# A change to a kernel

A Trainium2 kernel in Tile. Each change is traced through the code before it is run; then its result is given, and at the end why.

## The inputs

From the reference program:

~~~python
kernel_name = 'mk_recurrent_d1_jaxref_r4_2a51d3'
~~~

The reference program's inputs, by name, type and shape:

~~~text
L0_attn_x: float32 [8, 512, 512]
L0_attn_Wq: float32 [512, 256]
L0_attn_Wk: float32 [512, 256]
L0_attn_Wkg1: float32 [512, 16]
L0_attn_Wkg2: float32 [16, 256]
L0_attn_bkg2: float32 [256]
L0_attn_Wv: float32 [512, 512]
L0_attn_Wg: float32 [512, 512]
L0_attn_bg: float32 [512]
L0_attn_Wo: float32 [512, 512]
L0_attn_ln1_w: float32 [512]
L0_attn_ln2_w: float32 [512]
L0_attn_W1: float32 [512, 1408]
L0_attn_W3: float32 [512, 1408]
L0_attn_W2: float32 [1408, 512]
L0_ffn_U: float32 [8, 512, 64]
L0_ffn_V: float32 [8, 64, 512]
L0_ffn_W1: float32 [512, 512]
L0_ffn_b1: float32 [512]
L0_ffn_W2: float32 [512, 8]
L0_ffn_b2: float32 [8]
~~~

## The kernel

This version passes the check below. Parts that the changes do not touch are left out, as marked.

~~~python
import math
from contextlib import ExitStack
import numpy as np
import concourse.bass as bass
import concourse.tile as tile
from concourse import mybir
from concourse.bass import ds
from concourse._compat import with_exitstack
F32 = mybir.dt.float32
F32R = mybir.dt.float32r
BF16 = mybir.dt.bfloat16
I32 = mybir.dt.int32
# ... lines 13 to 15 left out
PSUM = bass.MemoryType.PSUM
DRAM = bass.MemoryType.DRAM
P = 128
NB = 8
L = 512
D = 512
NCH = NB * L // P
NBLK = NCH // 2
KC = D // P
DQ = 256
NH = 16
HD = 32
NR = 16
NE = 8
FF = 1408
NF = FF // P
# ... lines 32 to 43 left out
):
# ... lines 45 to 64 left out
    const = ctx.enter_context(tc.tile_pool(name="const", bufs=1))
# ... lines 66 to 69 left out
    mask, ln2 = cb[:, :P], cb[:, P + DQ :]
# ... lines 71 to 78 left out
    flag = const.tile([1, 1], F32, name="flag")
    flag_i = const.tile([1, 1], I32, name="flag_i")
    def run(sch):
        sch.sort(key=lambda e: e[0])
        with tc.manual_schedule():
            for _, fn in sch:
                fn()
    w2ctx = ExitStack()
    w2p = w2ctx.enter_context(tc.tile_pool(name="w2p", bufs=1, side="right", reuse_waits="tile"))
# ... lines 88 to 91 left out
    def load_w2(sch, t, step, pl):
# ... lines 93 to 97 left out
        def dma():
            r["raw"] = pl.tile([P, D], F32, tag="raw", name="raw", bufs=4)
            sync.dma_start(out=r["raw"], in_=src[k * P : (k + 1) * P, :])
        def scale():
            if sc is not None:
                dve.tensor_scalar(r["raw"], r["raw"], sc[:, k : k + 1], None, ALU.mult)
# ... lines 104 to 113 left out
            dve.tensor_tensor(lo, r["raw"], hi.bitcast(F32), ALU.subtract)
        sch.append((t, dma))
        for d, fn in ((13.8, scale), (19.2, mean), (19.5, center), (21.2, lambda: act.copy(hi, r["raw"])), (23.3, split)):
# ... lines 117 to 119 left out
    a2 = p1.enter_context(tc.tile_pool(name="a2", bufs=2))
    psT = p1.enter_context(tc.tile_pool(name="psT", bufs=2, space=PSUM))
    psM = p1.enter_context(tc.tile_pool(name="psM", bufs=4, space=PSUM))
    psS = p1.enter_context(tc.tile_pool(name="psS", bufs=2, space=PSUM))
    T1 = 25.45
    def bank(pl, name):
        return pl.tile([P, 512], F32, tag="b", name=name)
# ... lines 127 to 138 left out
    def weight_ops(sch):
        raws = {}
        def dma(src, w, k, tag):
            def go():
                if tag == "rr":
                    if k % 2 == 0:
                        raws["rr"] = a2.tile([P, 2, 512], F32, tag=tag, name="raw", bufs=1)
                    r = raws["rr"][:, k % 2]
                else:
                    r = a2.tile([P, 512], F32, tag=tag, name="raw", bufs=4 if tag == "raw" else 2)
# ... lines 149 to 153 left out
        def lo(w, k):
            return lambda: dve.tensor_tensor(w[1][:, k], raws[id(w), k], w[0][:, k].bitcast(F32), ALU.subtract)
        def lo_f1(w, k):
            e = pool if k > 1 else dve
            return lambda: e.tensor_tensor(w[1][:, k], raws[id(w), k], w[0][:, k].bitcast(F32), ALU.subtract)
# ... lines 159 to 164 left out
        def qk_lo(w, k):
            def go():
                for q, sc in ((0, ln1), (1, ln1k)):
                    c = slice(q * DQ, (q + 1) * DQ)
                    dve.scalar_tensor_tensor(w[1][:, k, c], raws[id(w), k][:, c], sc[:, k : k + 1],
                                             w[0][:, k, c].bitcast(F32), ALU.mult, ALU.subtract)
            return go
        for src, w, tags, td, th, tl, fh, fl in (
            (F1, F1w, ("raw",) * 4, -29.0, (-14.2, -14.1, -13.0, -12.8), (-13.0, -12.4, -12.9, -12.75), hi, lo_f1),
            (Wqk, QKw, ("va", "va", "rr", "rr"), -28.4, (0.5, 1.9, 3.3, 3.6), (1.1, 2.5, 3.65, 3.8), qk_hi, qk_lo),
            (VT, Vw, ("vh", "vh", "vl", "vl"), -20.0, (5.0, 7.0, 7.1, 7.2), (7.145, 7.146, 7.18, 7.2), hi, lo),
            (Ur, Uw, ("raw",) * 4, -6.0, (T1 + 4.0, T1 + 5.2, T1 + 6.6, T1 + 7.4), (T1 + 4.6, T1 + 5.8, T1 + 7.2, T1 + 8.0), hi, lo),
        ):
            for k in range(KC):
                sch.append((td + 0.1 * k, dma(src, w, k, tags[k])))
                sch.append((th[k], fh(w, k)))
                sch.append((tl[k], fl(w, k)))
# ... lines 182 to 185 left out
        def g1l():
            dve.tensor_tensor(g1st[:, :, :, 1, :], b3(g1raw), g1st[:, :, :, 0, :].bitcast(F32), ALU.subtract)
        def f2s():
            act.copy(f2st[:, :, 0, :], f2raw)
            dve.tensor_tensor(f2st[:, :, 1, :], f2raw, f2st[:, :, 0, :].bitcast(F32), ALU.subtract)
            act.copy(g2st, g2raw[:96])
            dve.tensor_tensor(g2st[64:96], g2raw[64:96], g2st[64:96].bitcast(F32), ALU.subtract)
        sch.append((-29.4, lambda: sync.dma_start(out=ca, in_=pk_a)))
        sch.append((-28.5, lambda: sync.dma_start(out=cc, in_=pk_c)))
        sch.append((-18.0, lambda: sync.dma_start(out=cb, in_=pk_b)))
        sch.append((-7.0, lambda: dve.tensor_scalar(ln1k, ln1, KSCALE, None, ALU.mult)))
        sch.append((-0.9, lambda: act.copy(ones2, ones[:2, :96])))
        sch.append((-14.5, g1s))
        sch.append((-13.1, g1l))
        sch.append((-1.0, f2s))
    def ffn_block(sch, b, B):
# ... lines 202 to 204 left out
        def at(o, fn, o_end=None, o_beg=None, o_b1=None):
            if end and o_end is not None:
                o = o_end
            if b == 0 and o_beg is not None:
                o = o_beg
            if b == 1 and o_b1 is not None:
                o = o_b1 - T1
            sch.append((base + o, fn))
        r2b = r2_all[:, 2 * b : 2 * b + 2]
        def x_load():
            c["x"] = []
            for j in range(2):
# ... lines 217 to 219 left out
                c["x"].append(xt)
        def x_stats(js):
# ... lines 222 to 230 left out
            dve.tensor_scalar(c["ve"][:, s], c["mv"][:, s, 1], EPS, None, ALU.add)
# ... lines 232 to 234 left out
        def x_norm(js):
            for j in js:
                dve.tensor_scalar(c["x"][j], c["x"][j], c["mv"][:, j, 0:1], c["rs"][:, j : j + 1],
                                  ALU.subtract, ALU.mult)
        def x_ve():
# ... lines 240 to 242 left out
            dve.tensor_scalar(t, t, EPS, None, ALU.add)
# ... lines 244 to 248 left out
        def r2_lo():
            dve.tensor_tensor(c["r2s"][:, :, 1], r2b, c["r2s"][:, :, 0].bitcast(F32), ALU.subtract)
# ... lines 251 to 282 left out
        def trans(key, src, j):
            def go():
                pt = c[key, j] = bank(psT, "p" + key)
                s = c[src][j]
                for k in range(KC):
                    nc.tensor.transpose(pt[:, k * P : (k + 1) * P], s[:, k * P : (k + 1) * P], ident)
            return go
# ... lines 290 to 296 left out
        def x_lo(j):
            def go():
                s = slice(j * P, (j + 1) * P)
                dve.tensor_tensor(c["xl"][:, :, s], c["xT", j].rearrange("p (k t) -> p k t", k=KC),
                                  c["xh"][:, :, s].bitcast(F32), ALU.subtract)
            return go
        for j in range(2):
            at(-T1 + 15.95 + 0.44 * j, trans("xT", "x", j), None, -13.25 + 0.1 * j, 11.3 + 0.01 * j)
# ... lines 305 to 319 left out
        def z1l():
            dve.tensor_tensor(c["zs"][32:64], c["zf"][32:64], c["zs"][32:64].bitcast(F32), ALU.subtract)
# ... lines 322 to 325 left out
        for e in range(KC):
            def h_mm(e=e):
# ... lines 328 to 330 left out
                if e % 2 == 0:
                    c["ph"] = bank(psM, "ph")
# ... lines 333 to 336 left out
            def h_relu(e=e):
                c["hr", e] = a2.tile([P, 2 * P], F32, tag="hr", name="hr")
                act.activation(c["hr", e], c["ph", e], AF.Relu, bias=b1c[:, e : e + 1], scale=1.0)
            def h_hi(e=e):
                act.copy(c["hh"][:, e], c["hr", e])
            def h_lo(e=e):
                dve.tensor_tensor(c["hl"][:, e], c["hr", e], c["hh"][:, e].bitcast(F32), ALU.subtract)
# ... lines 344 to 352 left out
        def z_min():
            c["z"] = a2.tile([P, 2, 2, P], F32, name="z", bufs=1)
            for y in range(2):
                dve.tensor_scalar(c["z"][:, y].rearrange("p j t -> p (j t)"), c["pz"][:, y * 2 * P : (y + 1) * 2 * P],
                                  bkc[:, y : y + 1], 0.0, ALU.add, ALU.min)
        def z_abs():
            c["zt"] = a2.tile([P, 4, P], F32, tag="zt", name="zt", bufs=1)
            for y in range(2):
                act.activation(c["zt"][:, 2 * y : 2 * y + 2].rearrange("p j t -> p (j t)"),
                               c["pz"][:, y * 2 * P : (y + 1) * 2 * P], AF.Abs, bias=bkc[:, y : y + 1], scale=1.0)
        def z_exp():
            act.activation(c["zt"], c["zt"], AF.Exp, scale=-1.0)
        def z_g():
            z = c["z"] = c["z"].rearrange("p y j t -> p (y j) t")
            dve.tensor_tensor(z, z, c["zt"], ALU.subtract)
        def z_tot():
            z = c["z"]
            t = a2.tile([P, 4], F32, name="ztot", bufs=1)
            dve.tensor_reduce(t, z, AX.X, ALU.add)
            dve.scalar_tensor_tensor(z[:, :, 0], t, -0.5, z[:, :, 0], ALU.mult, ALU.add)
        def z_cum():
            c["cu"] = a2.tile([P, 4, P], F32, tag="zt", name="cu", bufs=1)
            for m in range(4):
                dve.tensor_tensor_scan(c["cu"][:, m], ones, c["z"][:, m], 0.0, ALU.mult, ALU.add)
# ... lines 377 to 384 left out
        def lg_mm():
            pl = c["pl"] = bank(psS, "pl")
            for k in range(KC):
                w = f2st[:, k].rearrange("p a e -> p (a e)")
                mm(pl[:16, : 2 * P], w, c["hh"][:, k], start=(k == 0), stop=False)
                mm(pl[:16, : 2 * P], w, c["hl"][:, k], start=False, stop=(k == KC - 1))
        def lg_copy():
            c["lg"] = a2.tile([16, 2 * P], F32, name="lg", bufs=1)
            act.copy(c["lg"], c["pl"][:16, : 2 * P])
# ... lines 394 to 400 left out
        def lg_max():
            l2 = c["l2"]
            al = c["al"] = a2.tile([P, 2, NE], F32, name="al")
            dve.tensor_tensor(al, l2[:, :, 0, :], l2[:, :, 1, :], ALU.add)
            dve.tensor_tensor(al, al, b2c[:, None, :].to_broadcast([P, 2, NE]), ALU.add)
            m = c["m"] = a2.tile([P, 2], F32, name="smx")
            dve.tensor_reduce(m, al, AX.X, ALU.max)
            dve.tensor_tensor(al, al, m[:, :, None].to_broadcast([P, 2, NE]), ALU.subtract)
        def lg_sum():
            al, m = c["al"], c["m"]
            dve.tensor_reduce(m, al, AX.X, ALU.add)
# ... lines 412 to 420 left out
        def qk_mm(a):
            ps = c["pqk", a] = bank(psM, "pqk")
# ... lines 423 to 427 left out
        def e_exp():
            for nm, sc in (("ep", 1.0 / 16.0), ("em", -1.0 / 16.0)):
                c[nm] = a2.tile([P, 2, 2, P], F32, name=nm, bufs=1)
                act.activation(c[nm].rearrange("p y j t -> p (y j) t"), c["cu"], AF.Exp, scale=sc)
# ... lines 432 to 442 left out
        def sp_1():
            c["rr"] = a2.tile([P, 2, 512], F32, tag="rr", name="rr", bufs=1)
            dve.tensor_tensor(c["rr"], qkv(), c["sp"][:, :, 0], ALU.subtract)
            dve.tensor_copy(c["sp"][:, :, 1], c["rr"])
        def sp_2():
            pool.tensor_tensor(c["sp"][:, :, 2], c["rr"], c["sp"][:, :, 1], ALU.subtract)
# ... lines 449 to 479 left out
        for j in range(2):
            def vx_mm(j=j):
                ps = c["pvx", j] = bank(psM, "pvx")
# ... lines 483 to 494 left out
            def v_lo(j=j):
                c["vl", j] = a2.tile([P, KC, P], F32R, tag="vl", name="vl")
                dve.tensor_tensor(c["vl", j], c["vT", j].rearrange("p (k t) -> p k t", k=KC),
                                  c["vh", j].bitcast(F32), ALU.subtract)
            def f_mm(j=j):
                ps = c["pf", j] = bank(psM, "pf")
# ... lines 501 to 511 left out
            at(T1 + 6.1 + 0.44 * j, trans("vT", "va", j), 21.2 + 0.01 * j)
# ... lines 513 to 518 left out
    sch, B = [], {}
# ... lines 520 to 524 left out
    def steepness():
# ... lines 526 to 529 left out
        dve.tensor_reduce(flag, pt[:1, :P], AX.X, ALU.min)
        dve.tensor_scalar(flag, flag, DECAY_MIN, None, ALU.is_lt)
        dve.tensor_tensor(ee_all, e_all[:, : NCH - 1], e_all[:, 1:], ALU.mult)
    sch.append(((NBLK - 1) * T1 + 27.0, steepness))
    def warm_up():
        z = a2.tile([P, 2 * P], F32, tag="hr", name="warm")
        dve.memset(z, 0.0)
        zb = z.bitcast(BF16)
        ps = bank(psM, "warm")
        for _ in range(12):
            mm(ps, zb[:, :P], zb, start=True, stop=True)
    sch.append((-30.0, warm_up))
    run(sch)
    p1.close()
    p3x = ExitStack()
    p3a = p3x.enter_context(tc.tile_pool(name="p3a", bufs=1, reuse_waits="tile"))
    p2 = ExitStack()
# ... lines 547 to 554 stand in the diff
    T2 = 12.8
    X = NCH * T2
    def gla_chunk(sch, i, C):
        c = C[i] = {}
        first = i % 4 == 0
        last = i % 4 == 3
        r2 = r2_all[:, i : i + 1]
        r2sq = r2sq_all[:, i : i + 1]
        base = i * T2
        v3 = lambda t: t.rearrange("p (h e) -> p h e", e=HD)
        def at(o, fn, o_end=None, o_pre=None):
            if i == NCH - 1 and o_end is not None:
                o = o_end
            if i == NCH - 2 and o_pre is not None:
                o = o_pre
            sch.append((base + o, fn))
        def load_x():
            c["xn"] = a2.tile([P, D], F32, tag="xn", name="xn", bufs=4)
            sync.dma_start(out=c["xn"], in_=xn_d[i])
        def load_s():
            c["ks"] = a2.tile([96, NE, 2, P], BF16, tag="ks", name="ks", bufs=2)
            c["qs"] = a2.tile([96, NE, 2, P], BF16, tag="qs", name="qs", bufs=2)
            v = sp_d[i // 2][i % 2].rearrange("s a (c h) y t -> s a c (h y t)", c=NR)
            for dst, a, slots in ((c["ks"], 1, KSLOT), (c["qs"], 0, QSLOT)):
                n = 0
                for s0, step, cnt in slots:
                    src = v[s0 : s0 + cnt, a] if step else v[s0 : s0 + 1, a].to_broadcast([cnt, NR, 2 * NE * P])
                    sync.dma_start(out=dst[n * NR : (n + cnt) * NR].rearrange("p h y t -> p (h y t)"), in_=src)
                    n += cnt
        def load_k():
            if not last:
                c["kt"] = a2.tile([P, DQ], F32, tag="kt", name="kt", bufs=2)
                sync.dma_start(out=c["kt"], in_=kt_d[i // 2][i % 2])
            if not first:
                c["qc"] = a2.tile([P, 2, P], F32, tag="qc", name="qc", bufs=2)
                sync.dma_start(out=c["qc"], in_=qc_d[i // 2][i % 2])
        at(-T2 + (-5.0 if i == 1 else 3.0), load_x)
        at(-T2 + 4.5, load_s)
        at(-T2 + 6.5, load_k)
        def trans(src):
            def go():
                c["pt"] = psT.tile([P, 512], F32, tag="b", name="pt")
                for k in range(KC):
                    nc.tensor.transpose(c["pt"][:, k * P : (k + 1) * P], c[src][:, k * P : (k + 1) * P], ident)
            return go
        def thi(key, bufs):
            def go():
                c[key + "h"] = a2.tile([P, KC, P], F32R, tag=key + "h", name=key + "h", bufs=bufs)
                act.copy(c[key + "h"], c["pt"].rearrange("p (k t) -> p k t", k=KC))
            return go
        def tlo(key, bufs):
            def go():
                c[key + "l"] = a2.tile([P, KC, P], F32R, tag=key + "l", name=key + "l", bufs=bufs)
                dve.tensor_tensor(c[key + "l"], c["pt"].rearrange("p (k t) -> p k t", k=KC),
                                  c[key + "h"].bitcast(F32), ALU.subtract)
            return go
        def proj(key, x, w):
            def go():
                ps = c[key] = psM.tile([P, 512], F32, tag="b", name=key)
# ... lines 614 to 616 left out
        at((6.3, 2.65, 4.85, 6.52, 6.55, 9.1)[min(i, 5)] - T2, trans("xn"))
        at((6.9, 3.22, 4.9, 6.53, 8.1, 9.6)[min(i, 5)] - T2, thi("x", 2))
        at((7.5, 3.23, 5.95, 6.9, 8.56, 10.6)[min(i, 5)] - T2, tlo("x", 2))
        at(0.0, proj("pv", "x", w2t["v"]))
        def v_a():
            c["v"] = a2.tile([P, D], F32, tag="v", name="v")
            act.activation(c["v"], c["pv"], AF.Copy, scale=r2sq)
        def v_b():
            c["vs"] = a2.tile([P, 3, D], BF16, tag="vs", name="vs", bufs=2)
            act.activation(c["vs"][:, 0], c["pv"], AF.Copy, scale=r2sq)
        def v_c():
            c["rv"] = a2.tile([P, D], F32, tag="rv", name="rv")
            dve.tensor_tensor(c["rv"], c["v"], c["vs"][:, 0], ALU.subtract)
# ... lines 630 to 633 left out
        at((4.0, 10.0, 8.1, 8.1, 10.15)[min(i, 4)], lambda: pool.tensor_tensor(c["vs"][:, 2], c["rv"], c["vs"][:, 1], ALU.subtract), 10.0)
        for y in range(2):
            def sc(y=y):
                ps = c["psc", y] = psC.tile([P, NE, P], F32, tag="b", name="psc")
# ... lines 638 to 643 left out
                c["at", y] = a2.tile([P, 3, NE, P], BF16, tag="at", name="at", bufs=3)
                act.copy(c["at", y][:, 0], c["am", y])
            def rr(y=y):
                (pool if i > 1 or (i, y) == (1, 0) else dve).tensor_tensor(c["am", y], c["am", y], c["at", y][:, 0], ALU.subtract)
            def a1(y=y):
                act.copy(c["at", y][:, 1], c["am", y])
            def a3(y=y):
                dve.tensor_tensor(c["at", y][:, 2], c["am", y], c["at", y][:, 1], ALU.subtract)
# ... lines 652 to 658 left out
        def g_a():
            c["gt"] = a2.tile([P, D], F32, tag="gt", name="gt", bufs=2)
            dve.scalar_tensor_tensor(c["gt"], c["pg"], r2, bgc, ALU.mult, ALU.add)
        at((8.53, 11.0, 6.95, 8.53)[min(i, 3)], g_a)
        at(11.9 if i else T2 + 7.15, lambda: act.activation(c["gt"], c["gt"], AF.Silu))
        if not last:
            def kvm():
                c["pk"] = psK.tile([P, 2, DQ], F32, tag="b", name="pk")
# ... lines 667 to 671 left out
            def kvs():
                if not first:
                    dve.tensor_tensor(c["kv"], c["kv"], C[i - 1]["Sn"], ALU.add)
            def kvn():
                c["Sn"] = a2.tile([P, 2, DQ], F32, tag="S", name="S", bufs=2)
                for y in range(2):
                    act.activation(c["Sn"][:, y], c["kv"][:, y], AF.Copy, scale=ee_all[:, i, y : y + 1])
            at(9.55, kvm)
            at(T2 + 0.9, kve)
            at(T2 + 1.5, kvs)
            at(T2 + (2.1, 6.06, 5.6, 2.1)[min(i, 3)], kvn)
        def inter():
            if not first:
                for y in range(2):
                    mm(c["po"][:, y, :, 0], c["qc"][:, y], C[i - 1]["Sn"][:, y].rearrange("p (h e) -> p h e", e=HD),
                       start=False, stop=True, skip_group_check=True)
        def av(y):
            def go():
                if y == 0:
                    c["po"] = psO.tile([P, 2, NE, 2, HD], F32, tag="b", name="po")
                a, vs = c["at", y], c["vs"]
                for hh in range(NE):
                    h = y * NE + hh
                    cs = slice(h * HD, (h + 1) * HD)
                    o = c["po"][:, y, hh]
# ... lines 697 to 699 left out
                for hh in range(NE):
                    cs = slice((y * NE + hh) * HD, (y * NE + hh + 1) * HD)
                    mm(c["po"][:, y, hh, 0], a[:, 0, hh], vs[:, 2, cs], start=False, stop=first and hh == NE - 1,
                       skip_group_check=True)
            return go
        at(T2 + 3.5, av(0), T2 + 1.0)
        at(T2 + 4.4, av(1), T2 + 1.9)
        at(T2 + 5.65, inter, T2 + 2.8)
        def n_o1():
            c["o1"] = a2.tile([P, 2, NE, HD], F32, tag="o1", name="o1")
            act.activation(c["o1"], c["po"][:, :, :, 1], AF.Copy, scale=r2)
        def n_oc():
            c["oc"] = a2.tile([P, D], F32, tag="oc", name="oc")
            dve.scalar_tensor_tensor(c["oc"].rearrange("p (y h e) -> p y h e", y=2, h=NE), c["po"][:, :, :, 0], r2, c["o1"],
                                     ALU.mult, ALU.add)
        def n_sq():
            c["sq"] = a2.tile([P, D], F32, tag="o1", name="sq")
            act.activation(c["sq"], c["oc"], AF.Square)
        def n_yg():
            c["yg"] = a2.tile([P, D], F32, tag="yg", name="yg")
            dve.tensor_tensor(c["yg"], c["oc"], c["gt"], ALU.mult)
        def n_vr():
            c["vr"] = a2.tile([P, NH], F32, tag="vr", name="vr", bufs=2)
            dve.tensor_reduce(c["vr"], v3(c["sq"]), AX.X, ALU.add)
            dve.tensor_scalar(c["vr"], c["vr"], 1.0 / HD, EPS, ALU.mult, ALU.add)
        def n_rs():
            c["rs"] = a2.tile([P, NH], F32, tag="rs", name="rs", bufs=2)
            pool.tensor_tensor(c["rs"], c["vr"], neghalf, ALU.pow)
        def n_y():
            c["y"] = c["yg"]
            pool.tensor_tensor(v3(c["y"]), v3(c["yg"]), c["rs"][:, :, None].to_broadcast([P, NH, HD]), ALU.mult)
        at(T2 + (6.55 if i else 4.45), n_o1, T2 + 3.7)
        at(T2 + (7.1 if i else 4.6), n_oc, T2 + 4.2)
        at(T2 + (8.0 if i else 5.915), n_sq, T2 + 4.8)
        at(T2 + (7.7 if i else 10.905), n_yg, T2 + 4.8)
# ... lines 735 to 743 stand in the diff
                c["x2"] = p3a.tile([P, D], F32, tag="mx", name="x2", bufs=2)
            else:
                c["x2"] = a2.tile([P, D], F32, tag="x2", name="x2")
            dve.tensor_tensor(c["x2"], c["pw"], c["xn"], ALU.add)
        def x2_store():
# ... lines 749 to 759 stand in the diff
    NSB = 4
    TA, TW = 9.1, 5.22
    TB = NF * (TA + TW)
    base3 = X + 17.5
    d2p = {}
    SLOT = {"A11": 2, "A12": 3, "A22": 1, "S1": 4, "S2": 5, "S3": 6, "S4": 7}
    HOME = {"A11": "wvh", "S2": "wvl", "A12": "wgh", "S3": "wgl", "A22": "woh", "S4": "wol"}
    ORDER = ("A11", "S2", "A12", "S3", "S1", "A22", "S4")
    BM = {"B22": 0, "B11": 1, "B21": 2, "T1": 3, "T2": 4, "T3": 5, "T4": 6}
    rows128 = lambda d, i: d[i * P : (i + 1) * P, :]
    S, Bm = [{} for _ in range(NSB)], {}
    def x_prep(sch, s, times, dS):
        c = S[s]
        c["R"] = {}
        def x_load(t):
            def go():
                c["mx", t] = p3a.tile([P, D], F32, tag="mx", name="mx", bufs=2)
                sync.dma_start(out=c["mx", t], in_=x2_d[8 * s + t])
            return go
        def x_sq(t):
            def go():
                c["ms", t] = p3a.tile([P, 1], F32, tag="ms", name="ms", bufs=2)
                if t % 4 not in c["R"]:
                    c["R"][t % 4] = p3a.tile([P, 8, 2, P], F32, tag="R", name="R", bufs=4)
                sq = c["R"][t % 4][:, 4:6].rearrange("p a b t -> p (a b t)")
                act.activation(sq, c["mx", t], AF.Square, accum_out=c["ms", t])
            return go
        def x_ms(t):
            return lambda: dve.tensor_scalar(c["ms", t], c["ms", t], 1.0 / D, EPS, ALU.mult, ALU.add)
        def x_r(t):
            return lambda: pool.tensor_tensor(c["ms", t], c["ms", t], neghalf[:, :1], ALU.pow)
        def x_n(t):
            return lambda: dve.tensor_scalar(c["mx", t], c["mx", t], c["ms", t], None, ALU.mult)
        def x_T(t):
            def go():
                pt = c["mpt", t] = (d2p["T"].tile([P, 512], F32, tag="T", name="mpt") if s else psT.tile([P, 512], F32, tag="b", name="mpt"))
                for k in range(KC):
                    nc.tensor.transpose(pt[:, k * P : (k + 1) * P], c["mx", t][:, k * P : (k + 1) * P], ident)
            return go
        def x_R(t):
            def go():
                r = c["R"][t % 4][:, 2:4] if t < 4 else c["R"][t % 4][:, 0:2]
                r = r.rearrange("p a b t -> p (a b) t")
                for k in range(KC):
                    act.activation(r[:, k], c["mpt", t][:, k * P : (k + 1) * P], AF.Copy, scale=ln2[:, k : k + 1])
            return go
        def x_S(p, n):
            def go():
                r = c["R"][p]
                o, a, b, op = ((4, 0, 1, ALU.add), (6, 2, 0, ALU.subtract), (5, 4, 2, ALU.subtract), (7, 3, 5, ALU.subtract))[n]
                dve.tensor_tensor(r[:, o], r[:, a], r[:, b], op)
            return go
        for n, t in enumerate((0, 4, 1, 5, 2, 6, 3, 7)):
            for u, fn in zip(times(n), (x_load(t), x_sq(t), x_ms(t), x_r(t), x_n(t), x_T(t), x_R(t))):
                sch.append((u, fn))
            if t > 3:
                for i, d in enumerate(dS):
                    sch.append((u + d, x_S(t - 4, i)))
    def a_conv(sch, s, m, p, th, tl, eng):
        c = S[s]
        r = lambda: c["R"][p][:, SLOT[m]]
        cs = slice(p * P, (p + 1) * P)
        def hi():
            if m not in c:
                pl, tag = (w2p, HOME[m]) if m in HOME else (p3a, "S1")
                c[m] = pl.tile([P, 2, 2, 512], F32R, tag=tag, name=m)
            act.copy(c[m][:, 0, :, cs], r())
        def lo():
            eng.tensor_tensor(c[m][:, 1, :, cs], r(), c[m][:, 0, :, cs].bitcast(F32), ALU.subtract)
        sch.append((th, hi))
        sch.append((tl, lo))
    def b_ops(sch, g, times):
# ... lines 832 to 845 stand in the diff
            dve.tensor_tensor(t[:, 2], w[:, 1], w[:, 0], ALU.subtract)
            dve.tensor_tensor(t[:, 1], w[:, 1], t[:, 0], ALU.subtract)
            dve.tensor_tensor(t[:, 3], w[:, 3], t[:, 1], ALU.subtract)
        def part(n):
            return (c["raw"][:, 1:], slice(0, 3)) if n == 0 else (c["t"], slice(3, 7))
        def hi(n):
            def go():
                if n == 0:
                    pl = d2p["d2"] if g % 2 else p3a
                    for j in "hl":
                        c[j] = pl.tile([P, 7, 2 * P], F32R, tag=f"b{j}{g % 2}", name=f"b{j}")
                src, s = part(n)
                act.copy(c["h"][:, s], src)
            return go
        def lo(n):
            def go():
                src, s = part(n)
                pool.tensor_tensor(c["l"][:, s], src, c["h"][:, s].bitcast(F32), ALU.subtract)
            return go
# ... lines 865 to 871 stand in the diff
                if a == "A11":
                    e["X"] = psK.tile([P, 512], F32, tag="b", name="X")
# ... lines 874 to 880 stand in the diff
                    ah, al = c[a][:, 0, k], c[a][:, 1, k]
                    mm(o, bh, ah, start=start and k == 0, stop=False, skip_group_check=True)
                    mm(o, bh, al, start=False, stop=False, skip_group_check=True)
# ... lines 884 to 890 stand in the diff
        def p1c():
            act.copy(tmp("P1"), e["X"])
        def u2():
            dve.tensor_tensor(tmp("U2"), e["P1"], e["Y"], ALU.add)
        def sa1():
            if f == 0:
                c["u"] = d2p["d2"].tile([P, NF, 2, 512], F32, tag="u", name="u")
            act.activation(u(0), e["X"], AF.Silu)
        def u3():
            dve.tensor_tensor(tmp("U3"), e["P1"], e["Y"], ALU.add)
        def c22():
            dve.tensor_tensor(e["U3"], e["U3"], e["Z"], ALU.add)
        def c21():
            dve.tensor_tensor(e["P1"], e["P1"], e["Y"], ALU.add)
        def sa2():
            act.activation(u(1), e["P1"], AF.Silu)
        def c12():
# ... lines 908 to 950 stand in the diff
            return go
        for o, fn in ((-TW, w_dma), (-3.6, w_hi), (-3.0, w_lo), (-TW + 0.1, u_hi(0)), (-TW + 0.2, u_lo(0)), (-2.5, u_hi(1)),
                      (-2.4, u_lo(1)), (0.0, wo(0)), (2.6, wo(1))):
            sch.append((t0 + o, fn))
    def f_ops(sch, s, t, tl, tw):
        c = S[s]
        i = 8 * s + t
        end = s == NSB - 1
        e = {}
        def f_load():
            if t % 2 == 0:
                c["fr"] = p3a.tile([P, 4, 512], F32, tag="R", name="fr", bufs=4)
            k = 2 * (t % 2)
            e["xg"], e["fg"] = c["fr"][:, k], c["fr"][:, k + 1]
            e["fx"] = p3a.tile([P, D], F32, tag="mx", name="fx", bufs=2)
            sync.dma_start(out=e["xg"], in_=x2_d[i])
            sync.dma_start(out=e["fg"], in_=f_d[i])
            sync.dma_start(out=e["fx"], in_=rows128(x_f, i))
        def f_silu():
            act.activation(e["fg"], e["fg"], AF.Silu)
        def f_mul():
            pool.tensor_tensor(e["xg"], e["xg"], e["fg"], ALU.mult)
            pool.tensor_tensor(e["xg"], e["xg"], e["fx"], ALU.add)
        def f_o():
            dve.tensor_tensor(e["fg"], c["po", t], e["fg"], ALU.mult)
        def f_s():
            (dve if end and t > 5 else pool).tensor_tensor(e["xg"], e["xg"], e["fg"], ALU.add)
        def f_st():
            sync.dma_start(out=rows128(out_f, i), in_=e["xg"])
        for u, fn in ((tl, f_load), (tl + 3.3, f_silu), (tl + 3.9, f_mul), (tw - 5.2 + 0.65 * (t + 1), f_o),
                      (tw - 4.6 + 0.65 * (t + 1), f_s), (tw - 3.0 + (1.25 if not end else 0.65) * (t + 1), f_st)):
# ... lines 982 to 1015 stand in the diff
    steep = nc.values_load(flag_i[0:1, 0:1], min_val=0, max_val=1)
    with tc.If(steep > 0):
        with ExitStack() as ps:
            exact_path(ps, tc, x, Wqk, Wkg1, Wkg2, bkg2, Wv, Wg, bg, Wo, W123, c_ind,
                       f_all, ident, ln1, ln1k, ln2, bd, neghalf, out)
def exact_path(ctx, tc, x, Wqk, Wkg1, Wkg2, bkg2, Wv, Wg, bg, Wo, W123, c_ind,
               f_all, ident, ln1, ln1k, ln2, bd, neghalf, out):
    nc = tc.nc
    sync, act, dve, pool, mm = nc.sync, nc.scalar, nc.vector, nc.gpsimd, nc.tensor.matmul
    wp = ctx.enter_context(tc.tile_pool(name="xw", bufs=1))
    sb = ctx.enter_context(tc.tile_pool(name="xs", bufs=1))
    tp = ctx.enter_context(tc.tile_pool(name="xt", bufs=2))
    psA = ctx.enter_context(tc.tile_pool(name="xpa", bufs=4, space=PSUM))
    psO = ctx.enter_context(tc.tile_pool(name="xpo", bufs=1, space=PSUM))
    def bank():
        return psA.tile([P, 512], F32, tag="b", name="xb")
    def load(src, n, scale, name):
        w = wp.tile([P, KC, n], F32, name=name)
        sync.dma_start(out=w, in_=src.rearrange("(k p) n -> p k n", p=P))
        if scale is not None:
            for k in range(KC):
                dve.tensor_scalar(w[:, k], w[:, k], scale[:, k : k + 1], None, ALU.mult)
# ... lines 1038 to 1053 left out
    w13 = wp.tile([P, 2, NF, KC, P], F32, name="xw13")
    w2 = wp.tile([P, NF, D], F32, name="xw2")
    for f in range(NF):
# ... lines 1057 to 1060 left out
    for k in range(KC):
        dve.tensor_scalar(w13[:, :, :, k], w13[:, :, :, k], ln2[:, k : k + 1], None, ALU.mult)
# ... lines 1063 to 1078 left out
    with tc.For_i(0, NB, 1) as b:
# ... lines 1080 to 1084 left out
        for t in range(4):
# ... lines 1086 to 1093 left out
            dve.tensor_scalar(r[:, 0:1], mv[:, 1:2], EPS, None, ALU.add)
# ... lines 1095 to 1097 left out
            dve.tensor_scalar(r[:, 1:2], r[:, 1:2], EPS, None, ALU.add)
            rsqrt(r[:, 1:2], 1)
            dve.tensor_scalar(xt, xt, mv[:, 0:1], r[:, 0:1], ALU.subtract, ALU.mult)
# ... lines 1101 to 1111 left out
        po = [psO.tile([P, 512], F32, tag=f"o{t}", name=f"xo{t}") for t in range(4)]
        for y in range(2):
# ... lines 1114 to 1120 left out
            dve.tensor_scalar(z, pz, bkc[:, y : y + 1], None, ALU.add)
            act.activation(aT, z, AF.Abs)
            act.activation(aT, aT, AF.Exp, scale=-1.0)
            act.activation(aT, aT, AF.Ln, bias=1.0)
            dve.scalar_tensor_tensor(aT, z, 0.0, aT, ALU.min, ALU.subtract)
            act.activation(aT, aT, AF.Exp, scale=1.0 / 16.0)
            for eh in range(2):
# ... lines 1128 to 1133 left out
                for el in range(NR):
# ... lines 1135 to 1140 left out
                    dve.tensor_tensor_scan(sc, aT, kv, 0.0, ALU.mult, ALU.add)
                    dve.tensor_tensor(sc, sc, qT, ALU.mult)
                    for t in range(4):
                        o = po[t].rearrange("p (y h e) -> p y h e", y=2, h=NE)[:, y, :, e]
# ... lines 1145 to 1147 left out
        for t in range(4):
# ... lines 1149 to 1152 left out
            dve.tensor_tensor(gt, pg, bgc, ALU.add)
            act.activation(gt, gt, AF.Silu)
            pv = po[t].rearrange("p (h e) -> p h e", e=HD)
            mu = tp.tile([P, NH], F32, name="xmu")
            dve.tensor_reduce(mu, pv, AX.X, ALU.add)
            dve.tensor_scalar(mu, mu, 1.0 / HD, None, ALU.mult)
            oc = tp.tile([P, NH, HD], F32, tag="kv", name="xoc")
            dve.tensor_tensor(oc, pv, mu[:, :, None].to_broadcast([P, NH, HD]), ALU.subtract)
            sq = tp.tile([P, NH, HD], F32, tag="sc", name="xsq")
            dve.tensor_tensor(sq, oc, oc, ALU.mult)
            dve.tensor_reduce(mu, sq, AX.X, ALU.add)
            dve.tensor_scalar(mu, mu, 1.0 / HD, EPS, ALU.mult, ALU.add)
# ... lines 1165 to 1173 left out
            dve.tensor_tensor(xs[:, t], pw, xs[:, t], ALU.add)
# ... lines 1175 to 1177 left out
            dve.tensor_scalar(ms, ms, 1.0 / D, EPS, ALU.mult, ALU.add)
# ... lines 1179 to 1182 left out
        for f in range(NF):
# ... lines 1184 to 1190 left out
            for t in range(4):
                mm(pm[t], u[:, t * P : (t + 1) * P], w2[:, f], start=(f == 0), stop=(f == NF - 1))
        for t in range(4):
# ... lines 1194 to 1200 left out
            dve.tensor_tensor(s, pm[t], s, ALU.add)
            dve.tensor_tensor(s, s, ft, ALU.mult)
            dve.tensor_tensor(s, s, xt, ALU.add)
            sync.dma_start(out=ob[rows, :], in_=s)
_CHP = np.arange(DQ).reshape(2, NE, NR).transpose(0, 2, 1).reshape(-1)
def _prepare(inputs):
# ... lines 1207 to 1218 left out
    w123 = [A(n).reshape(KC, P, NF, P).transpose(2, 1, 0, 3).reshape(NF, P, KC * P) for n in ("W3", "W1")]
    return {
# ... lines 1221 to 1229 left out
        "W123": np.concatenate(w123 + [A("W2").reshape(NF, P, D)], axis=2),
        "Ur": Fn("U").transpose(0, 2, 1).reshape(D, D),
        "VT": Fn("V").reshape(D, D).T,
# ... lines 1233 to 1235 left out
        "pk_c": np.concatenate([ones, np.tile(g2, (P // NR, 1)), bk.reshape(2, P).T, rows(Fn("b1")), rep(Fn("b2")),
# ... lines 1237 to 1239 left out
def kernel(**inputs):
# ... lines 1241 to 1245 left out
    for name, a in _prepare(inputs).items():
        a = np.ascontiguousarray(a)
        arrays[f"in_{name}_dram"] = a
        args.append(nc.dram_tensor(f"in_{name}_dram", a.shape, mybir.dt.from_np(a.dtype), kind="ExternalInput").ap())
    args.append(nc.dram_tensor("out_0_dram", (NB, L, D), F32, kind="ExternalOutput").ap())
# ... lines 1251 to 1254 left out
~~~

## The check

Each version is built for the chip and then run in the instruction-level simulator with its race detector on. The run must end, and the outputs must be finite and agree with the reference within bounds. A version can fail by a data race, a semaphore race, a deadlock, NaN or inf, wrong values, a read of memory that it has not written, or a refusal by the build. The simulator fills memory that was never written with NaN and refuses most reads of bytes that still belong to an earlier tile. Tile gives a tile its slot at its first write; tiles of one tag take their slots in the order in which the code first writes them, while other ready work may be reordered; a deadlock over slots is found when the kernel is built.

## Change 1, to the kernel above

~~~diff
--- before.py
+++ after.py
@@ -547,8 +547,8 @@
     a2 = p2.enter_context(tc.tile_pool(name="b2", bufs=1, reuse_waits="tile"))
     psK = p3x.enter_context(tc.tile_pool(name="qsK", bufs=1, space=PSUM, reuse_waits="tile"))
     psM = p3x.enter_context(tc.tile_pool(name="qsM", bufs=2, space=PSUM, reuse_waits="tile"))
+    psC = p3x.enter_context(tc.tile_pool(name="qsC", bufs=1, space=PSUM, reuse_waits="tile"))
     psT = p2.enter_context(tc.tile_pool(name="qsT", bufs=1, space=PSUM, reuse_waits="tile"))
-    psC = p2.enter_context(tc.tile_pool(name="qsC", bufs=1, space=PSUM, reuse_waits="tile"))
     psO = p2.enter_context(tc.tile_pool(name="qsO", bufs=1, space=PSUM, reuse_waits="tile"))
     bdv = bd.rearrange("p h e -> p (h e)")[:, None, :].to_broadcast([P, 2, DQ])
     maskb = mask[:, None, :].to_broadcast([P, NE, P])
@@ -735,9 +735,9 @@
         at(T2 + (8.55 if i else 5.955), n_vr, T2 + 5.4)
         at(T2 + (10.05 if i else 10.05), n_rs, T2 + 6.1)
         at(T2 + (10.1 if i else 10.91), n_y, T2 + 9.1)
-        at(2 * T2 + (6.0, 5.7, 5.7, 2.6)[min(i, 3)], trans("y"), T2 + 11.8, 2 * T2 + 3.6)
-        at(2 * T2 + (6.05, 6.0, 6.0, 3.8)[min(i, 3)], thi("y", 1), T2 + 12.3, 2 * T2 + 4.3)
-        at(2 * T2 + (6.1, 6.3, 6.3, 5.3)[min(i, 3)], tlo("y", 1), T2 + 12.8, 2 * T2 + 4.75)
+        at(2 * T2 + (6.0, 5.7, 5.7, 2.6)[min(i, 3)], trans("y"), T2 + 11.8, 2 * T2 + 4.7)
+        at(2 * T2 + (6.05, 6.0, 6.0, 3.8)[min(i, 3)], thi("y", 1), T2 + 12.3, 2 * T2 + 4.5)
+        at(2 * T2 + (6.1, 6.3, 6.3, 5.3)[min(i, 3)], tlo("y", 1), T2 + 12.8, 2 * T2 + 5.0)
         at(2 * T2 + 10.4, proj("pw", "y", w2t["o"]), T2 + 14.8, 2 * T2 + 6.6)
         def x2():
             if i >= NCH - 2:
@@ -749,11 +749,10 @@
             sync.dma_start(out=x2_d[i], in_=c["x2"])
         at(2 * T2 + 13.05, x2, T2 + 17.4, 2 * T2 + 9.3)
         if i >= NCH - 2:
-            sch3.append((X + 12.0, x2_store))
+            sch.append((X + (17.47 if i == NCH - 1 else 12.0), x2_store))
         else:
             at(2 * T2 + 14.5, x2_store)
     bgc = a2.tile([P, D], F32, name="bgc")
-    sch3 = []
     sch, C = [(-2.0 * T2, lambda: sync.dma_start(out=bgc, in_=bg.partition_broadcast(P)))], {}
     for i in range(NCH):
         gla_chunk(sch, i, C)
@@ -832,14 +831,16 @@
         f = g % NF
         c = Bm[g] = {}
         def dma():
-            if g:
+            if g > 1:
                 c["raw"] = d2p["d2"].tile([P, 4, 2 * P], F32, tag="br", name="br", bufs=2)
+            elif g == 1:
+                c["t"], c["raw"] = (S[0]["R"][p][:, 2:6].rearrange("p a b t -> p a (b t)") for p in (2, 3))
             else:
                 c["all"] = p3a.tile([P, 8, 2 * P], F32, tag="R", name="br0", bufs=4)
                 c["raw"], c["t"] = c["all"][:, :4], c["all"][:, 4:]
             sync.dma_start(out=c["raw"].rearrange("p a m -> p (a m)"), in_=W123[f, :, :1024])
         def adds():
-            if g:
+            if g > 1:
                 c["t"] = d2p["d2"].tile([P, 4, 2 * P], F32, tag="bt", name="bt")
             w, t = c["raw"], c["t"]
             dve.tensor_tensor(t[:, 0], w[:, 0], w[:, 2], ALU.subtract)
@@ -865,7 +866,8 @@
         for u, fn in zip(times, (dma, adds, hi(0), hi(1), lo(0), lo(1))):
             sch.append((u, fn))
     def ab_ops(sch, s, f, t0):
-        c, b = S[s], Bm[s * NF + f]
+        g = s * NF + f
+        c, b = S[s], Bm[g]
         e = {}
         def prod(dst, a, m, start):
             def go():
@@ -874,7 +876,7 @@
                 if a == "S2":
                     e["Y"] = psM.tile([P, 512], F32, tag="b", name="Y")
                 if a == "S1":
-                    e["Z"] = d2p["T"].tile([P, 512], F32, tag="Z", name="Z")
+                    e["Z"] = d2p["T"].tile([P, 512], F32, tag="Z", name="Z") if g else psC.tile([P, 2, 512], F32, tag="b", name="Z")[:, 0]
                 o, i = e[dst], BM[m]
                 for k in range(2):
                     bh, bl = (b[j][:, i, k * P : (k + 1) * P] for j in "hl")
@@ -884,7 +886,11 @@
                     mm(o, bl, ah, start=False, stop=k == 1, skip_group_check=True)
             return go
         def tmp(n):
-            e[n] = d2p["d2"].tile([P, 512], F32, tag=n, name=n)
+            if g:
+                e[n] = d2p["d2"].tile([P, 512], F32, tag=n, name=n)
+            else:
+                p, o = {"P1": (0, 2), "U2": (0, 4), "U3": (1, 2)}[n]
+                e[n] = c["R"][p][:, o : o + 2].rearrange("p a b t -> p (a b t)")
             return e[n]
         def u(h):
             return c["u"][:, f, h]
@@ -908,43 +914,52 @@
             dve.tensor_tensor(e["U2"], e["U2"], e["Z"], ALU.add)
         def gate(h):
             return lambda: dve.tensor_tensor(u(h), u(h), e["U3" if h else "U2"], ALU.mult)
-        for o, fn in (
-            (0.0, prod("X", "A11", "B11", True)), (1.3, prod("Y", "S2", "T2", True)), (2.6, prod("X", "A12", "B21", False)),
-            (3.9, prod("Y", "S3", "T3", False)), (5.2, prod("Z", "S1", "T1", True)), (6.5, prod("Y", "A22", "T4", False)),
-            (7.8, prod("Z", "S4", "B22", False)),
-            (1.35, p1c), (2.65, u2), (3.95, sa1), (5.25, u3), (6.55, c22), (7.85, c21), (8.6, sa2),
-            (9.15, c12), (9.2, gate(1)), (9.25, gate(0)),
-        ):
+        ops = (prod("X", "A11", "B11", True), prod("Y", "S2", "T2", True), prod("X", "A12", "B21", False),
+               prod("Y", "S3", "T3", False), prod("Z", "S1", "T1", True), prod("Y", "A22", "T4", False),
+               prod("Z", "S4", "B22", False), p1c, u2, sa1, u3, c22, c21, sa2, c12, gate(1), gate(0))
+        times = (0.0, 1.3, 2.6, 3.9, 5.2, 6.5, 7.8, 1.35, 2.65, 3.95, 5.25, 6.55, 7.85, 8.6, 9.15, 9.2, 9.25)
+        if g == 0:
+            o = X - t0
+            times = [o + x for x in (3.1, 5.5, 8.0, 9.0, 12.5, 17.46, 17.6, 3.3, 8.1, 17.456, 9.1, 18.8, 18.65, 18.9, 18.95, 19.1, 19.15)]
+        elif g == 1:
+            o = X - t0
+            times = [o + x for x in (17.455, 17.7, 17.9, 18.2, 18.3, 18.4, 18.5, 17.47, 18.0, 18.1, 18.25, 18.6, 18.75, 18.8, 18.85, 18.9, 18.95)]
+        for o, fn in zip(times, ops):
             sch.append((t0 + o, fn))
     def wo_ops(sch, s, f, t0):
         c = S[s]
         e = {}
-        d2 = d2p["d2"]
         def w_dma():
-            e["w"] = d2.tile([P, 512], F32, tag="w2r", name="w2r")
+            e["w"] = d2p["d2"].tile([P, 512], F32, tag="w2r", name="w2r")
             sync.dma_start(out=e["w"], in_=W123[f, :, 1024:])
         def w_hi():
-            e["wh"] = d2.tile([P, 512], F32R, tag="w2h", name="w2h", bufs=2)
+            e["wh"] = d2p["d2"].tile([P, 512], F32R, tag="w2h", name="w2h", bufs=2)
             act.copy(e["wh"], e["w"])
         def w_lo():
-            e["wl"] = d2.tile([P, 512], F32R, tag="w2l", name="w2l", bufs=2)
+            e["wl"] = d2p["d2"].tile([P, 512], F32R, tag="w2l", name="w2l", bufs=2)
             dve.tensor_tensor(e["wl"], e["w"], e["wh"].bitcast(F32), ALU.subtract)
         def u_hi(h):
             def go():
-                e["uh", h] = d2.tile([P, 512], F32R, tag="uh", name="uh", bufs=3)
+                e["uh", h] = d2p["d2"].tile([P, 512], F32R, tag="uh", name="uh", bufs=3)
                 act.copy(e["uh", h], c["u"][:, f, h])
             return go
         def u_lo(h):
             def go():
-                e["ul", h] = d2.tile([P, 512], F32R, tag="ul", name="ul", bufs=3)
+                e["ul", h] = d2p["d2"].tile([P, 512], F32R, tag="ul", name="ul", bufs=3)
                 dve.tensor_tensor(e["ul", h], c["u"][:, f, h], e["uh", h].bitcast(F32), ALU.subtract)
             return go
         def wo(h):
             def go():
                 if f == 0:
                     for t in range(4 * h, 4 * h + 4):
-                        pl, tag = ((psK, "b"), (psM, "b"), (psM, "b"), "o0", "Z", "T", "o1", "o2")[t] if t < 3 else (d2p["T"], (0, 0, 0, "o0", "Z", "T", "o1", "o2")[t])
-                        c["po", t] = pl.tile([P, 512], F32, tag=tag, name=f"mo{t}")
+                        if t == 2:
+                            pair = psC.tile([P, 2, 512], F32, tag="b", name="mo23")
+                        if t in (2, 3):
+                            c["po", t] = pair[:, t - 2]
+                        else:
+                            pl, tag = {0: (psK, "b"), 1: (psM, "b"), 4: (psM, "b"), 5: (d2p["T"], "o"),
+                                       6: (d2p["T"], "Z"), 7: (d2p["T"], "T")}[t]
+                            c["po", t] = pl.tile([P, 512], F32, tag=tag, name=f"mo{t}")
                 for t in range(4):
                     s_ = slice(t * P, (t + 1) * P)
                     mm3(c["po", 4 * h + t], e["uh", h][:, s_], e["ul", h][:, s_], e["wh"], e["wl"], f == 0, f == NF - 1)
@@ -982,34 +997,35 @@
             sch.append((u, fn))
     x_prep(sch, 0, lambda n: [(13.0 + n) * T2 + o for o in (-6.0, 1.0, 1.1, 3.0, 5.35, T2 - 0.05, T2 + 0.3)], (0.9, 0.9, 0.9, 0.9))
     b_ops(sch, 0, [11.0 * T2 + o for o in (0.0, 8.0, 9.0, 9.3, 9.8, T2)])
-    run(sch)
-    p2.close()
     p3 = ExitStack()
-    d2p["d2"] = p3.enter_context(tc.tile_pool(name="d2", bufs=1, reuse_waits="tile"))
-    d2p["T"] = p3.enter_context(tc.tile_pool(name="rsT", bufs=1, space=PSUM, reuse_waits="tile"))
-    for n, m in enumerate(ORDER):
+    def turn():
+        p2.close()
+        d2p["d2"] = p3.enter_context(tc.tile_pool(name="d2", bufs=1, reuse_waits="tile"))
+        d2p["T"] = p3.enter_context(tc.tile_pool(name="rsT", bufs=1, space=PSUM, reuse_waits="tile"))
+    sch.append((X + 17.45, turn))
+    for m, th, tl in zip(ORDER, (0.0, 0.9, 4.6, 4.9, 5.5, 17.46, 17.6), (0.3, 1.5, 6.0, 6.1, 6.2, 17.5, 17.65)):
         for p in range(4):
-            a_conv(sch3, 0, m, p, base3 + 1.3 * n - 5.0 + 0.1 * p, base3 + 1.3 * n - 4.5 + 0.1 * p, dve)
+            a_conv(sch, 0, m, p, X + th + 0.01 * p, X + tl + 0.01 * p, dve)
     for s in range(NSB):
         Bs = base3 + s * TB
         Ws = Bs + NF * TA
         for f in range(NF):
             t0 = Bs + TA * f
-            ab_ops(sch3, s, f, t0)
+            ab_ops(sch, s, f, t0)
             g = s * NF + f + 1
             if g < NSB * NF:
-                b_ops(sch3, g, [t0 + o for o in (-8.6, 3.4, 2.0, 4.8, 2.8, 5.8)])
+                b_ops(sch, g, [t0 + o for o in (-8.6, 3.4, 2.0, 4.8, 2.8, 5.8)] if g > 1 else [X + o for o in (11.0, 14.0, 17.455, 17.47, 17.455, 17.465)])
         for f in range(NF):
-            wo_ops(sch3, s, f, Ws + TW * f)
+            wo_ops(sch, s, f, Ws + TW * f)
         for t in range(8):
-            f_ops(sch3, s, t, Ws + 18.0 + 3.6 * t, Ws + NF * TW)
+            f_ops(sch, s, t, Ws + 18.0 + 3.6 * t, Ws + NF * TW)
         if s < NSB - 1:
-            x_prep(sch3, s + 1, lambda n: [Bs + TA * (n + 1) + o for o in (0.0, 4.0, 7.9, 8.0, TA + 1.9, TA + 3.85, TA + 4.85)],
+            x_prep(sch, s + 1, lambda n: [Bs + TA * (n + 1) + o for o in (0.0, 4.0, 7.9, 8.0, TA + 1.9, TA + 3.85, TA + 4.85)],
                    (1.1, 2.4, 3.7, TA - 2.95))
             for k in range(28):
-                a_conv(sch3, s + 1, ORDER[k % 7], k // 7, Ws + 0.3 + 0.6 * k, Ws + 0.7 + 0.6 * k, pool if k % 2 else dve)
-    sch3.append((base3 + NSB * TB - 20.0, lambda: dve.tensor_copy(flag_i, flag)))
-    run(sch3)
+                a_conv(sch, s + 1, ORDER[k % 7], k // 7, Ws + 0.3 + 0.6 * k, Ws + 0.7 + 0.6 * k, pool if k % 2 else dve)
+    sch.append((base3 + NSB * TB - 20.0, lambda: dve.tensor_copy(flag_i, flag)))
+    run(sch)
     p3.close()
     p3x.close()
     w2ctx.close()
~~~

### Trace

1. Hunks in order.
- psC moves from p2 to p3x, so it survives p2.close().
- For `i == NCH-2`, the y transposes get new `o_pre` offsets. They touch the psT tag "b" and the `yh` and `yl` tags.
- x2_store joins `sch`. For i=31 it runs at X+17.47.
- b_ops g==1 uses R tiles of S[0] for `raw` and `t`.
- ab_ops g==0 puts Z in psC and its temporaries in R.
- New time lists cover g 0 and g 1. The wo accumulators 2 and 3 share one psC pair.
- `turn` closes p2 inside the single run at X+17.45 and opens d2 and rsT.
- The a_conv times for s=0 are new, and everything is in one `run(sch)`.

2. PSUM space. Before the turn: psK takes 1 bank, psM 2, psC 2 (8*128*4 = 4096 B), psT 1 and psO 2 (2*8*2*32*4 = 4096 B), which makes 8. After the turn: 1+2+2 plus rsT tags T, Z and o, which also makes 8. Each [:, j] of the psC pair is 2048 B, one bank. PSUM fits. The close order within PSUM is psO then psT, both above psC, so moving psC keeps the nesting.

3. New y offsets, NCH=32, i=30. `at(o, fn, o_end, o_pre)` picks `o_pre` when i == NCH-2, and base is 30*T2. So trans("y") is at X+4.7, thi("y",1) at X+4.5 and tlo("y",1) at X+5.0. `sch.sort(key=lambda e: e[0])` then `fn()` runs thi before trans. The removed values were 3.6, 4.3 and 4.75, in the right order. What does thi read? It executes `act.copy(c["yh"], c["pt"]...)`, and `c["pt"]` is set only inside trans. For chunk 30 its value at X+4.5 is therefore the tile made by trans("xn") at 29*T2+9.1.

4. Is that tile still in its slot? psT has bufs=1 and one tag. The code's first writes run: pt(x30) at 29*T2+9.1, pt(y28) at 30*T2+2.6, pt(x31) at 30*T2+9.1, pt(y29) at 31*T2+2.6, then thi(y30) reading pt(x30), then pt(y30) at X+4.7. The read is made on a tile after three successors in its only slot. A tile's release depends on all its accessors, so pt(x30) is held until thi(y30) has run, and pt(y28) cannot get the slot before it.

5. Can thi(y30) run early to free it? It writes `yh`, tag "yh", bufs=1. Its slot comes after yh(y28) and yh(y29), in code order. yh(y28) is the copy of pt(y28), which waits for the release of pt(x30), which waits for thi(y30). That closes a cycle: pt(y28) waits for pt(x30), which waits for thi(y30), then for yh(y29) and yh(y28), then for pt(y28) again. No reordering of other work breaks it. If the release were instead fixed when the successor was made, the read would land on another tile's bytes, and yh would come from the wrong transpose.

6. i=31 for comparison: T2+11.8, 12.3 and 12.8 give X+11.8, X+12.3 and X+12.8, in order. Its psT slot comes after tlo(y30) at X+5.0.

7. x2 and the mx tag. x2(30) is at X+9.3 and stored at X+12. x2(31) is at X+17.4, before the turn at X+17.45, so `c["xn"]` in a2 is still open. It is stored at X+17.47 from p3a. The next mx load is at Bs+TA = X+26.6. This holds.

8. R reuse. The slots read by a_conv are A11 2, S2 5, A12 3, S3 6 and S1 4, the last at X+6.23. A22 (1) and S4 (7) come at 17.46 and later. The dma for g=1 at X+11 writes R[3][2:6] and the adds at X+14 write R[2][2:6], after those reads. The g=0 temporaries use R[0] slots 2 to 5 and R[1] slots 2 and 3. P1 is at X+3.3 in R[0] slots 2 and 3, but A12's hi reads slot 3 at X+4.6. Is that slot still A12 then? p1c writes `c["R"][0][:, 2:4]`, which covers slot 3 of p=0, and a_conv("A12", p=0) reads it at X+4.6 and 6.0. P1 has overwritten it, so A12's columns for p=0 are P1's values. This is a second fault, finite and wrong.

9. b_ops g==1 times (11.0, 14.0, 17.455, 17.47, 17.455, 17.465) zip with (dma, adds, hi0, hi1, lo0, lo1). hi(1) is at 17.47 and lo(1) at 17.465. lo(1) reads `c["h"][:, 3:7]` when only hi(0) has written 0:3. That is a read of d2 bytes with no writer under that tile. The other g lists have 4.8 before 5.8 and 9.3 before T2. This is a third fault, met in simulation.

10. psK X: g=1's first product is at 17.455, while g=0's sa1 reads X at 17.456. With bufs=1 the PE write must wait for a later-coded ACT read. That read is on ACT and nothing it needs stands behind the PE write, so even if each engine keeps its order strictly PE only waits: this is not another slot block. Y: Y0 holds one psM slot, while pw(31) releases the other at X+17.4 for Y1, so that is fine.

11. Weighing. Three inversions or overwrites are certain: thi before trans for chunk 30, P1 over A12, and lo(1) before hi(1). The first forms a slot cycle in psT and yh, which is met when the kernel is built, before any simulated read or comparison. The read of unwritten h is next if the build gets through. The forecast is a deadlock over slots.

Verdict before the run: it deadlocks (chance of passing: 3 in 100).

### Result

The version deadlocked.

~~~text
DeadlockException: Deadlock detected!
Tile pt_11904 (needed by I-11905, InstMatmult from kernel.py::598) is waiting for a slot of tag 'b' of pool 'qsT' (bufs=1); all of that tag's slots are held by pt_11849.
Tile qc_12035 (needed by I-12036, InstDMACopy from kernel.py::590) is waiting for a slot of tag 'qc' (without tag= or offset=, a tile's tag is its name) of pool 'b2' (bufs=2); all of that tag's slots are held by qc_11626, qc_11817.
If the tiles on a line above must be live at the same time, raise bufs= for their tag or give some of them another tag.
  line 1267, in kernel: with _tile.TileContext(nc) as tc:
~~~

## Trying a fix

Steps 3 to 5 found this: pt_11904, refused in qsT with bufs=1, waits on pt_11849, the cycle through thi("y", 1) at 4.5 before trans("y") at 4.7. Steps 8 and 9 hold too. The new lists also read A22 and S4 before conversion, and c22 after S4's product.

~~~diff
--- before.py
+++ after.py
@@ -736,5 +736,5 @@
         at(T2 + (10.05 if i else 10.05), n_rs, T2 + 6.1)
         at(T2 + (10.1 if i else 10.91), n_y, T2 + 9.1)
-        at(2 * T2 + (6.0, 5.7, 5.7, 2.6)[min(i, 3)], trans("y"), T2 + 11.8, 2 * T2 + 4.7)
+        at(2 * T2 + (6.0, 5.7, 5.7, 2.6)[min(i, 3)], trans("y"), T2 + 11.8, 2 * T2 + 4.4)
         at(2 * T2 + (6.05, 6.0, 6.0, 3.8)[min(i, 3)], thi("y", 1), T2 + 12.3, 2 * T2 + 4.5)
         at(2 * T2 + (6.1, 6.3, 6.3, 5.3)[min(i, 3)], tlo("y", 1), T2 + 12.8, 2 * T2 + 5.0)
@@ -921,8 +921,8 @@
         if g == 0:
             o = X - t0
-            times = [o + x for x in (3.1, 5.5, 8.0, 9.0, 12.5, 17.46, 17.6, 3.3, 8.1, 17.456, 9.1, 18.8, 18.65, 18.9, 18.95, 19.1, 19.15)]
+            times = [o + x for x in (3.1, 5.5, 8.0, 9.0, 12.5, 17.56, 17.69, 6.3, 8.1, 17.452, 9.1, 13.0, 18.65, 18.9, 18.95, 19.1, 19.15)]
         elif g == 1:
             o = X - t0
-            times = [o + x for x in (17.455, 17.7, 17.9, 18.2, 18.3, 18.4, 18.5, 17.47, 18.0, 18.1, 18.25, 18.6, 18.75, 18.8, 18.85, 18.9, 18.95)]
+            times = [o + x for x in (17.455, 17.7, 17.9, 18.2, 18.3, 18.4, 18.5, 17.47, 18.0, 18.1, 18.25, 18.45, 18.75, 18.8, 18.85, 18.9, 18.95)]
         for o, fn in zip(times, ops):
             sch.append((t0 + o, fn))
@@ -1015,5 +1015,5 @@
             g = s * NF + f + 1
             if g < NSB * NF:
-                b_ops(sch, g, [t0 + o for o in (-8.6, 3.4, 2.0, 4.8, 2.8, 5.8)] if g > 1 else [X + o for o in (11.0, 14.0, 17.455, 17.47, 17.455, 17.465)])
+                b_ops(sch, g, [t0 + o for o in (-8.6, 3.4, 2.0, 4.8, 2.8, 5.8)] if g > 1 else [X + o for o in (11.0, 14.0, 17.455, 17.465, 17.455, 17.47)])
         for f in range(NF):
             wo_ops(sch, s, f, Ws + TW * f)
~~~

Chunk 30 now transposes y at 4.4 and copies it at 4.5, so the cycle over qsT is gone. P1 is written after A12's last read, hi(1) precedes lo(1), the A22 and S4 products follow all four conversions, and c22 reads Z before S4 is added. X of g=0 is read before X of g=1 is made. Tile and bank totals are unchanged. The risk is another slot order in left-out lines, or pools exchanged inside the schedule. Chance of passing: 77 in 100.

The patched version passed the check.

The run confirms that all the edits together build and pass; the patched version was not run on a chip. No hunk was tested alone: whether `sa1` at 17.452 was needed stays open. The patch cures the fault and, of the new y offsets, gives up only the later 4.7 for chunk 30's y transpose; for the other faults it also moves P1, the last two products and `sa1` of g 0, both `c22` entries, and `hi(1)` and `lo(1)` of g 1. Moving its `thi` between 4.7 and 5.0 would be another place. The single run and the early products of g 0 and g 1 stay.

## Why change 1 failed

The rule comes from Tile's stated behaviour: tiles of one tag are first written in code order, and a slot waits for the last use of its holder. The printed offsets 3.6, 4.3 and 4.75 kept each copy behind its own transpose before the change.

Other rules decide what the deadlock hid. In a time-sorted schedule an operand's bytes must be written before their reader and overwritten only after it. A sum in PSUM that one result takes in part must be read between its two products: `c22` needs Z after S1 and before S4.

On a chip. The build stops while the instructions are being ordered, so no program exists and nothing reaches a chip.

The trace in hindsight. The forecast of a deadlock over slots was right, and steps 3 to 5 decided it. Step 10's wait on the X tile is not tested by the runs, since the patched version moves `sa1` before the new X.

The further faults of steps 8 and 9 are real by the code, but no run showed them alone.

The trace missed two more, also never run alone. The A22 product at 17.46 and the S4 product at 17.6 came before their operands were fully converted; the patched version has them at 17.56 and 17.69. And `c22` came after the S4 product, at 18.8 after 17.6 for g 0 and at 18.6 after 18.5 for g 1, where the default times put it between S1 and S4 (5.2, 6.55, 7.8). The patched version has 13.0 before 17.69 and 18.45 before 18.5.

To carry over. When a change retimes entries of a time-sorted schedule whose closures share a name such as `c["pt"]`, check for every special-cased index that the producer sorts before its readers. A reader that sorts first picks up the previous tile under that name and, with one slot, can close a cycle.
